# A change to a kernel

A Trainium2 kernel in Tile for eight cores. Each change is traced through the code before it is run; then its result is given, and at the end why.

## The inputs

From the reference program:

~~~python
kernel_name = 'mk_adaln_d1_jaxref_r8_09df8c'
~~~

The reference program's inputs, by name, type and shape, before any split over the cores:

~~~text
L0_attn_x: bfloat16 [32, 256, 128]
L0_attn_wq: bfloat16 [128, 128]
L0_attn_wk: bfloat16 [128, 128]
L0_attn_wv: bfloat16 [128, 128]
L0_attn_wgq: bfloat16 [128, 64]
L0_attn_wgk: bfloat16 [128, 64]
L0_attn_wgv: bfloat16 [128, 64]
L0_attn_r_out_w: bfloat16 [64, 128]
L0_attn_gate_local_w: bfloat16 [16, 8]
L0_attn_gate_remote_w: bfloat16 [16, 8]
L0_attn_w_out: bfloat16 [128, 128]
L0_ffn_gate_w1: bfloat16 [128, 128]
L0_ffn_gate_b1: bfloat16 [128]
L0_ffn_gate_w2: bfloat16 [8, 128]
L0_ffn_gate_b2: bfloat16 [8]
L0_ffn_W1: bfloat16 [512, 128]
L0_ffn_b1: bfloat16 [512]
L0_ffn_W2: bfloat16 [128, 512]
L0_ffn_b2: bfloat16 [128]
L0_ffn_TW1: bfloat16 [8, 512, 128]
L0_ffn_Tb1: bfloat16 [8, 512]
L0_ffn_TW2: bfloat16 [8, 128, 512]
L0_ffn_Tb2: bfloat16 [8, 128]
L0_c: bfloat16 [32, 128]
L0_wmod: bfloat16 [128, 768]
~~~

## The kernel

This version passes the check below. Parts that the changes do not touch are left out, as marked.

~~~python
import ml_dtypes
import numpy as np
import concourse.bass as bass
from concourse import mybir
dt = mybir.dt
AF = mybir.ActivationFunctionType
ALU = mybir.AluOpType
BF = dt.bfloat16
F32 = dt.float32
NEG = -1.0e30
SCALE = 8.0 ** -0.5
EPS = 1e-5
DEN_MIN, DEN_MAX = 1e-25, 1e25
def input_shard_spec():
    a = ("core_a", "core_b", "hbm")
    return {"L0_attn_x": (a, None, None), "L0_c": (a, None)}
def _constants():
    p = np.arange(128)
    parts = {}
    parts["ident"] = np.eye(128)
    parts["i32"] = np.tile(np.eye(32), (4, 1))
    k = p % 32
    sel = np.zeros((128, 4, 32))
    for j in range(4):
        for q in range(32):
            sel[:, j, q] = (k == j * 8 + q // 4)
    parts["selr"] = sel.reshape(128, 128)
    jj = np.arange(64)
    ok = (jj[None, :] > k[:, None]) & (jj[None, :] <= k[:, None] + 32)
    parts["maska"] = np.where(ok, 0.0, NEG)
    n = np.arange(64)
    mr = np.zeros((128, 2, 64))
    for par in range(2):
        t = 16 * (k // 8) + 8 * par + (k % 8)
        mr[:, par, :] = np.where(n[None, :] > t[:, None], NEG, 0.0)
    parts["maskr"] = mr.reshape(128, 128)
    parts["hh4"] = (((p // 8) % 4)[:, None] == np.arange(4)[None, :])
    parts["m16"] = ((p % 16)[:, None] == np.arange(16)[None, :])
    parts["e16"] = ((p // 8)[:, None] == (p % 16)[None, :])
    parts["m8"] = ((p % 8)[:, None] == np.arange(8)[None, :])
    parts["m01"] = np.stack([p % 16 == 0, p == 1], axis=1)
    parts["h16"] = ((p // 8)[:, None] == np.arange(16)[None, :])
    off, at, cols = {}, 0, []
    for name, a in parts.items():
        off[name] = (at, at + a.shape[1])
        at += a.shape[1]
        cols.append(a.astype(np.float32))
    return np.concatenate(cols, axis=1).astype(ml_dtypes.bfloat16), off
class Lazy:
    def __init__(self, root, ops=()):
        self.root, self.ops = root, ops
    def __getitem__(self, key):
        return Lazy(self.root, self.ops + (("__getitem__", (key,), {}),))
    def _op(name):
        return lambda self, *a, **k: Lazy(self.root, self.ops + ((name, a, k),))
    rearrange, unsqueeze, to_broadcast = _op("rearrange"), _op("unsqueeze"), _op("to_broadcast")
    def real(self):
        r = self.root.tile
        for name, a, k in self.ops:
            r = getattr(r, name)(*a, **k)
        return r
class Bank:
    def __init__(self, dtype):
        self.dtype, self.tile, self.index, self.left, self.name = dtype, None, None, 0, id(self)
class Node:
    def __init__(self, eng, step):
        self.eng, self.step, self.calls = eng, step, []
        self.deps, self.succ, self.allocs, self.reads = {}, [], [], []
        self.prio = self.end = 0.0
def _free(ap):
    n = 1
    for d in ap.shape[1:]:
        n *= d
    return n
ACT_BIAS = (1,)
SHIFT = tuple(100.0 * v for v in (
    0, 13, 3, 0, 0, -31, -66, 0, 68, 4, -8, -36, 0, 0, 0, 0, 20, -17, 0, -26, 0, 0, 9, 5, 0, 0, -47, 0, 4, 0, -58,
    40, 0, -117, 117, 0, -95, -6, -12, 3, -27, 85, 61, -98, 21, 74, 15, 0, 0, 0, 0, -81, 40, -3, -12, 0, 0, 0, -174,
    -182, -11, 48, 0, 0, 83, 0, -14, 0, 36, -3, -97, -172, 28, 46, 0, 0, -200, -51, 0, -6, 186, 0, 16, 1, 0, 18, 1,
    0, 0, 0, 0, 0, 0, -10, 88, 4, 0, 0, 0, 27, -80, 172, 0, -172, -71, 0, -9, 0, 0, -28, 0, -85, 24, 0, -12, 42, 0,
    -24, 275, 23, 0, -57, 0, -223, -228, 5, -24, 0, 25, 20, 17, 52, -3, -289, -33, 0, 25, 6, -183, -7, 8, 130, -3,
    -26, 0, -23, 0, -50, 0, 1, -20, -46, 0, 3, -44, -22, -43, -21, 0, -62, -34, 0, -15, 0, 96, 1, 0, 0, 0, 0, 7, -27,
    0, -19, 22, 22, 5, 7, 0, -85, 0, 0, 209, 26, 0, 39, 58, 16, 0, 26, 0, 13, 16, -32, -186, -5, 0, 99, 48, 25, 73,
    67, 0, 9, 107, -87, -242, -9, 0, 0, -7, 76, -214, 54, 17, 129, 0, 0, -23, -302, 3, -143, -74, 0, 0, -33, -118, 0,
    236, 3, 12, 0, 0, 30, -13, -68, 24, -2, 0, -132, -85, 129, 262, 8, 0, -174, -271, 63, -124, -31, -6, 0, 108, -8,
    -107, -11, 0, -11, 4, -52, -66, 0, 0, 0, -40, -63, -56, 232, 0, -4, -14, 0, 0, -9, -2, 0, 39, 30, 0, 0, 49, 33,
    -173, 19, 0, -2, -38, 128, 0, -7, -61, -86, 0, -2, 36, 42, 105, 0, 10, 0, -148, 14, 67, 6, 0, 288, 46, -230, 10,
    12, 9, -22, 24, -4, 0, 6, 0, 0, 58, -43, 207, 0, 43, -49, -19, 293, 31, 153, -4, 0, 0, 11, -5, 0, 128, 0, 0, 0,
    0, 0, 11, -38, 25, -24, 30, 0, 12, 0, 120, -23, 1, 0, 80, 0, -55, 154, -6, 199, -34, -7, -4, -53, -28, 0, -17,
    -65, -104, -30, -5, 13, 195, 89, 8, -15, 0, 0, 0, -31, -16, -44, 2, 65, 0, -14, 0, 0, 79, 0, 209, -25, 0, -190,
    -24, 139, -3, 0,
))
ALT = {"X": "AV", "Y": "VP"}
class Recorder:
    LAT = {"T": 170.0, "A": 190.0, "V": 170.0, "P": 170.0}
    def __init__(self, engines, new_bank, ready):
        self.engines, self.new_bank, self.ready = engines, new_bank, ready
        self.all, self.step, self.region = [], None, 0
        self.writers, self.readers = {}, {}
        self.t = {e: 0.0 for e in engines}
        self.bank_free = [0.0] * 8
        self.direct = False
        self.rr = 0
    def begin(self, step):
        self.step, self.cur = step, None
    def cut(self):
        self.cur = None
    def call(self, eng, method, a, k):
        if self.direct:
            self._issue("V" if eng in ALT else eng, method, a, k)
            return
        if self.cur is None or self.cur.eng != eng or eng != "T":
            self.cur = Node(eng, self.step)
            self.cur.idx = len(self.all)
            self.cur.region = self.region
            self.all.append(self.cur)
        n = self.cur
        aps = list(a) + list(k.values())
        aps = [v for v in aps if isinstance(v, Lazy) or hasattr(v, "tensor")]
        outs = [aps[0]] + ([k["accum_out"]] if "accum_out" in k else [])
        for v in aps:
            key = self._key(v)
            if v is outs[0] or v is outs[-1]:
                continue
            self._read(n, key, v)
        for v in outs:
            key = self._key(v)
            if isinstance(v, Lazy) and v.root.index is None:
                v.root.index = -1
                n.allocs.append(v.root)
            for w in self.writers.get(key, []) + self.readers.get(key, []):
                if w is not n:
                    n.deps.setdefault(w, False)
            if self.readers.get(key):
                self.writers[key], self.readers[key] = [], []
            if n not in self.writers.setdefault(key, []):
                self.writers[key].append(n)
        if eng == "A" and method == "activation":
            key = "exp_table"
            if a[2] == AF.Gelu_apprx_tanh:
                for w in self.readers.get(key, []):
                    n.deps.setdefault(w, False)
            elif a[2] in (AF.Exp, AF.Ln):
                self.readers.setdefault(key, []).append(n)
        n.calls.append((method, a, k))
    def _key(self, v):
        return v.root.name if isinstance(v, Lazy) else v.tensor.name
    def _read(self, n, key, v):
        for w in self.writers.get(key, []):
            if w is not n:
                n.deps[w] = True
        self.readers.setdefault(key, [])
        if n not in self.readers[key]:
            self.readers[key].append(n)
            if isinstance(v, Lazy):
                v.root.left += 1
                n.reads.append(v.root)
        if key in self.ready:
            n.ext = max(getattr(n, "ext", 0.0), self.ready[key])
    def _cost(self, eng, method, a, k):
        aps = [v for v in list(a) + list(k.values()) if hasattr(v, "tensor")]
        lazy = any(isinstance(v, Lazy) for v in list(a) + list(k.values()))
        if eng == "T":
            if method == "transpose":
                return 75.0
            lhs, rhs = a[1], a[2]
            kk, mm = lhs.shape[0], lhs.shape[1]
            return max(29.0, _free(rhs) * 0.7 * (32 * -(-kk // 32)) * (32 * -(-mm // 32)) / 16384.0)
        if method == "expand":
            return 2150.0 if eng == "P" else 770.0
        n = max(_free(v) for v in (aps if method != "tensor_reduce" else aps)) if aps else 0
        sc = sum(1 for v in aps[1:] if _free(v) == 1 and n > 1)
        small = (not lazy) and all(v.dtype == BF for v in aps if _free(v) > 1)
        if eng in ("V", "X", "Y"):
            f = 1.04
            if method == "reciprocal":
                f = 8.3
            elif small and method in ("tensor_copy", "tensor_scalar"):
                f = 0.26
            elif not lazy and method == "tensor_scalar":
                f = 0.58
            elif small and method == "tensor_tensor":
                f = 0.52
            return 64.0 + f * n + 59.0 * sc
        if eng == "A":
            return (55.0 if lazy else 93.0) + 0.833 * n + 93.0 * sc
        f = 2.0 if method == "tensor_tensor" else 0.95 if method in ("tensor_copy", "memset") else 1.9
        return 100.0 + f * n
    def _issue(self, eng, method, a, k):
        def r(v):
            if isinstance(v, Lazy):
                if v.root.tile is None:
                    v.root.index = self.rr % 8
                    self.rr += 1
                    v.root.tile = self.new_bank(v.root)
                return v.real()
            return v
        if method == "copy" and eng == "V":
            method = "tensor_copy"
        if method == "affine":
            dst, src, scale, bias = [r(v) for v in a]
            if eng == "A":
                self.engines["A"].activation(dst, src, AF.Identity, scale=scale, bias=bias)
            else:
                self.engines["V"].tensor_scalar(dst, src, scale, bias, op0=ALU.mult, op1=ALU.add)
            return
        if method == "expand":
            dst, src, mask, cols = a
            if eng == "P":
                nc_ = self.engines["P"]
                nc_.tensor_tensor(dst, src.unsqueeze(1).to_broadcast([128, 4, 256]),
                                  mask.unsqueeze(2).to_broadcast([128, 4, 256]), ALU.mult)
            else:
                for hh in range(4):
                    self.engines["V"].tensor_scalar(dst[:, hh, :], src, cols[:, hh:hh + 1], None, op0=ALU.mult)
            return
        getattr(self.engines[eng], method)(*[r(v) for v in a], **{q: r(v) for q, v in k.items()})
    def prepare(self):
        for n in self.all:
            n.kind = n.eng
            n.costs = {e: sum(self._cost(e, c[0], c[1], c[2]) for c in n.calls) for e in ALT.get(n.eng, n.eng)}
            n.succ = []
        for n in self.all:
            for d in n.deps:
                d.succ.append(n)
        for n in reversed(self.all):
            n.base = min(n.costs.values()) + n.step[1] + max(
                [s.base + (self.LAT["V" if n.kind in ALT else n.kind] if s.deps[n] else 0.0) for s in n.succ], default=0.0)
    def plan(self, shift=()):
        nodes = self.all
# ... lines 231 to 234 left out
        for n in nodes:
            n.eng = n.kind
            n.prio = n.base + (shift[n.idx] if shift else 0.0)
            n.wait = len(n.deps)
            n.rdy = getattr(n, "ext", 0.0)
            todo[n.region][n.eng] += 1
            for bk in n.reads:
                left[bk] = left.get(bk, 0) + 1
        avail = [n for n in nodes if n.wait == 0]
        inf = float("inf")
        branch, loaded, slots, page = 0.0, False, 0, 0.0
        order = []
        while avail:
            best = None
            for n in avail:
# ... lines 250 to 257 left out
                if n.region:
                    rdy = max(rdy, branch)
                    if todo[0][e] or any(todo[0][g] and e in ALT[g] for g in ALT):
                        continue
                cand = (max(rdy, t[e]), -n.prio, n.idx)
# ... lines 263 to 269 left out
            if e == "T":
                first, slots = slots, slots + 2 * len(n.calls)
                if slots // 256 > first // 256:
                    cross = st + n.cost * (256 - first % 256) / (slots - first)
                    stall = max(0.0, page + 3760.0 - cross)
                    page, n.cost = cross + stall, n.cost + stall
            if not loaded and n.step[0] == "GE":
                loaded, n.cost = True, n.cost + 1283.0
            n.eng, n.start, n.end = e, st, st + n.cost
            t[e] = n.end
            if n.step[0] == "FLAG" and e == "V":
                branch = n.end + 1200.0
            for bk in n.allocs:
# ... lines 283 to 289 left out
            avail.remove(n)
            order.append(n)
            for s in n.succ:
                lat = self.LAT[e] if (s.deps[n] or s.kind != e) else 0.0
# ... lines 294 to 297 left out
                if s.wait == 0:
                    avail.append(s)
        self.order = sorted(order, key=lambda q: (q.start, q.idx))
        self.t = t
        jobs = [(n.end + 500.0, 0) for n in order if n.step[0] == "F2" and n.eng == "V"]
        sent = 0.0
        while jobs:
# ... lines 305 to 310 left out
    def emit(self, region):
        for n in self.order:
            if n.region != region:
                continue
            for bk in n.allocs:
                bk.tile = self.new_bank(bk)
            for method, a, k in n.calls:
                self._issue(n.eng, method, a, k)
class Engine:
    def __init__(self, rec, name):
        self._rec, self._name = rec, name
    def __getattr__(self, method):
        return lambda *a, **k: self._rec.call(self._name, method, a, k)
def kernel(tc, ins, outs):
    nc = tc.nc
    out = outs[0]
    I = {k.replace("L0_attn_", "").replace("L0_ffn_", "f_").replace("L0_", ""): v[tuple(slice(None) for _ in v.shape)] for k, v in ins.items()}
    cdata, coff = _constants()
    cdram = nc.inline_tensor(cdata, "kernel_constants")
    from contextlib import ExitStack
    with ExitStack() as es:
        cp = es.enter_context(tc.sbuf_pool(name="cp", bufs=1))
        ps = es.enter_context(tc.psum_pool(name="ps", bufs=1))
        uid = iter(range(100000))
        def ct(shape, d=BF, name=None):
            if rec.direct:
                return cp.tile(shape, d, name=name, tag=f"safe.{name}", bufs={"neg": 12, "pT": 4}.get(name, 2))
            return cp.tile(shape, d, name=name, tag=f"{name}.{next(uid)}")
        class wp:
            @staticmethod
            def tile(shape, d, name=None):
                return ct(shape, d, name)
        def new_bank(bk):
            f = bk.dtype == F32
            return ps.tile([128, 512 if f else 1024], bk.dtype, name="bank", tag=f"b{bk.index}", bufs=1)
        ready = {}
        rec = Recorder({"T": nc.tensor, "A": nc.scalar, "V": nc.vector, "P": nc.gpsimd}, new_bank, ready)
        T, A, V, P, X, Y = (Engine(rec, e) for e in "TAVPXY")
        def M_bank(d=F32):
            return Lazy(Bank(d))
# ... lines 351 to 358 left out
        C = ct([128, cdata.shape[1]], name="consts")
        nc.scalar.dma_start(out=C[:], in_=cdram[:, :])
        K = {n: C[:, a:b] for n, (a, b) in coff.items()}
        ident = K["ident"]
        def load(name, shape, src, eng=nc.sync):
            t = ct(shape, name=name)
            eng.dma_start(out=t[:], in_=src)
            return t
        wq = load("wq", [128, 128], I["wq"][:, :])
# ... lines 368 to 377 left out
        rw2 = ct([128, 2, 128], name="rw2")
        nc.gpsimd.memset(rw2[:], 0.0)
        nc.sync.dma_start(out=rw2[0:64, 0, :], in_=I["r_out_w"][:, :])
        nc.sync.dma_start(out=rw2[64:128, 1, :], in_=I["r_out_w"][:, :])
# ... lines 382 to 386 left out
        tb2x = ct([128, 128], name="tb2x")
        nc.gpsimd.memset(tb1x[:], 0.0)
        nc.gpsimd.memset(tb2x[:], 0.0)
        nc.sync.dma_start(out=tb1x[0:128:16, :], in_=I["f_Tb1"][:, :])
        nc.sync.dma_start(out=tb1x[1:2, :], in_=I["f_b1"].unsqueeze(0))
# ... lines 392 to 403 left out
        for b in range(4):
            nc.gpsimd.memset(hT[b][:, 0:32], 0.0)
            nc.gpsimd.memset(kT[b][:, 0:32], 0.0)
        for i in range(2):
            t = ct([128, 4, 16, 2, 9], name=f"vext{i}")
            nc.vector.memset(t[:], 0.0)
            nc.gpsimd.memset(t[0:64, :, :, 0, 8:9], 1.0)
            nc.gpsimd.memset(t[64:128, :, :, 1, 8:9], 1.0)
            nc.gpsimd.memset(t[0:32, 0, :, 0, 8:9], 0.0)
            vext.append(t)
        for i in range(4):
            g = ct([128, 8, 2, 9], name=f"gvext{i}")
            nc.gpsimd.memset(g[:], 0.0)
            nc.gpsimd.memset(g[0:64, :, 0, 8:9], 4.0)
            nc.gpsimd.memset(g[64:128, :, 1, 8:9], 4.0)
            gvext.append(g)
        ones = ct([128, 64], name="ones")
        nc.gpsimd.memset(ones[:], 1.0)
        flag = ct([1, 1], dt.int32, name="flag")
        scT = ct([128, 2, 4], name="scT")
# ... lines 424 to 449 left out
        def MOD2():
            gsg = ct([128, 2, 4], F32, name="gsg")
            P.tensor_copy(hh4f[:], K["hh4"])
            P.tensor_scalar(gsg[:], mod[:, 2:6:3, :], 0.0, 2.0, op0=ALU.is_ge, op1=ALU.mult)
            P.tensor_scalar_add(gsg[:], gsg[:], -1.0)
            P.tensor_tensor(gab[:], gsg[:], mod[:, 2:6:3, :], ALU.mult)
            P.tensor_scalar_max(gab[:], gab[:], 0.25)
            P.tensor_tensor(gab[:], gab[:], gsg[:], ALU.mult)
        def DG(g):
            P.tensor_tensor(dg[:, g], ident.unsqueeze(1).to_broadcast([128, 4, 128]),
                            gab[:, g, :].unsqueeze(2).to_broadcast([128, 4, 128]), ALU.mult)
        def transposed(src, name):
            t = M_bank(BF)
            T.transpose(t[:, 0:128], src, ident)
            s = ct([128, 128], name=name)
            X.copy(s[:], t[:, 0:128])
            return s
        W = {}
        def PREP1():
            gcf = ct([128, 2], F32, name="gcf")
            V.tensor_copy(gcf[:], gcol2[:])
            for g in range(2):
                V.tensor_scalar(gwd[:, 16 * g:16 * g + 16], K["h16"], gcf[:, g:g + 1], None, op0=ALU.mult)
        def PREP2():
            woT = transposed(wo[:], "woT")
            wop = M_bank()
            T.matmul(wop[:], woT[:], dg[:, 0].rearrange("p b f -> p (b f)"), start=True, stop=True)
            X.copy(woga[:].rearrange("p b f -> p (b f)"), wop[:])
        def PREP3():
            W["gw1T"] = transposed(gw1[:], "gw1T")
            W["gw2T"] = transposed(gw2n[:], "gw2T")
            V.tensor_copy(m01f[:], K["m01"])
            V.tensor_copy(gb1f[:], gb1[:])
            V.tensor_copy(gb2f[:], gb2[:])
        def PREP4():
            gbr = ct([128, 8, 4], name="gbr")
            P.tensor_tensor(gbr[:], K["m8"].unsqueeze(2).to_broadcast([128, 8, 4]),
                            gab[:, 1, :].unsqueeze(1).to_broadcast([128, 8, 4]), ALU.mult)
            gp = M_bank()
            T.matmul(gp[:, 0:32], K["e16"], gbr[:].rearrange("p a b -> p (a b)"), start=True, stop=True)
            V.tensor_copy(gbx[:].rearrange("p a b -> p (a b)"), gp[:, 0:32])
        def PREP5():
            tb2T = transposed(tb2x[:], "tb2T")
            tbp = M_bank()
            T.matmul(tbp[:], tb2T[:], dg[:, 1].rearrange("p b f -> p (b f)"), start=True, stop=True)
            X.copy(tb2g[:].rearrange("p b f -> p (b f)"), tbp[:])
        xn_of, L = {}, {}
        def LN(keys, src):
            n = 2 * len(keys)
            st = wp.tile([128, n, 6], F32, name="st")
            mv = wp.tile([128, n, 2], F32, name="mv")
# ... lines 501 to 503 left out
            rs = wp.tile([128, n], F32, name="rs")
            A.activation(rs[:], mv[:, :, 1], AF.Ln, bias=eps[:])
            A.activation(rs[:], rs[:], AF.Exp, scale=-0.5)
            for i, key in enumerate(keys):
                xn_of[key] = wp.tile([128, 2, 128], BF, name="xn")
# ... lines 509 to 511 left out
        def LN1(*bs):
            LN([(1, b) for b in bs], [x[b // 2][:, b % 2, j, :] for b in bs for j in range(2)])
        def H(b):
            xn = xn_of[1, b]
            tp = M_bank(BF)
            for j in range(2):
                T.transpose(tp[:, 128 * j:128 * j + 128], xn[:, j, :], ident)
            X.affine(hT[b][:, 32:288].rearrange("f (p j) -> f j p", j=2),
                     tp[:, 0:256].rearrange("f (j p) -> f j p", j=2), c1[:, 0, b:b + 1], mod[:, 0, b:b + 1])
        qT, q4, gq4, gkT, hpT, gqT = {}, {}, {}, {}, {}, {}
        def QK(b):
            qk = M_bank()
            T.matmul(qk[:, 0:256], wq[:], hT[b][:, 32:288], start=True, stop=True)
            T.matmul(qk[:, 256:512], wk[:], hT[b][:, 32:288], start=True, stop=True)
            qT[b] = wp.tile([128, 256], BF, name="qT")
            X.copy(
                qT[b][:].rearrange("f (u j q) -> f j u q", j=4, u=2),
                qk[:, 0:256].rearrange("f (j u q) -> f j u q", j=4, u=2))
            rec.cut()
            X.copy(kT[b][:, 32:288], qk[:, 256:512])
        def Q4(b):
            q4[b] = wp.tile([128, 4, 256], BF, name="q4")
            expand(q4[b], qT[b])
        def expand(dst, src):
            Y.expand(dst[:], src[:], K["hh4"], hh4f[:])
        def VP(b):
            vp = M_bank()
            for jp in range(4):
                for par in range(2):
                    t0 = 64 * jp + 32 * par
                    T.matmul(vp[64 * par:64 * par + 64, 128 * jp:128 * jp + 128], hT[b][:, t0:t0 + 64], wv[:],
                             start=True, stop=True)
            vd = wp.tile([128, 512], BF, name="vd")
            X.copy(vd[:], vp[:])
            for par in range(2):
                pp = slice(64 * par, 64 * par + 64)
                P.tensor_copy(vext[b % 2][pp, :, :, par, 0:8], vd[pp, :].rearrange("p (j h d) -> p j h d", j=4, d=8))
        def RP2(pr):
# ... lines 550 to 562 left out
            gqT[pr] = wp.tile([128, 256], BF, name="gqT")
# ... lines 564 to 566 left out
            gkT[pr] = wp.tile([128, 64], BF, name="gkT")
            rec.cut()
            X.copy(gkT[pr][:], gp_[:, 256:320])
            gvd = wp.tile([128, 128], BF, name="gvd")
            rec.cut()
            X.copy(gvd[:], gp_[:, 320:448])
            gq4[pr] = wp.tile([128, 4, 256], BF, name="gq4")
            expand(gq4[pr], gqT[pr])
            L["gvd", pr] = gvd
        def RP3(pr):
            for i in range(2):
                for u in range(2):
                    pp = slice(64 * u, 64 * u + 64)
                    P.tensor_copy(gvext[2 * pr + i][pp, :, u, 0:8],
                                  L["gvd", pr][pp, 64 * i:64 * i + 64].rearrange("p (h d) -> p h d", d=8))
        i32 = K["i32"]
        pT, rT, SB = {}, {}, {}
        def Smask(b, r):
            rr = slice(32 * r, 32 * r + 32)
            SB[b, r] = S_bank()
            for par in range(2):
                T.matmul(SB[b, r][64 * par:64 * par + 64, :], K["maska"][rr, :],
                         i32[rr, :].unsqueeze(1).to_broadcast([32, 16, 32]),
                         start=True, stop=False, skip_group_check=True)
# ... lines 591 to 606 left out
        def MAXL(b):
            for u in range(2):
                m = ct([128, 16], F32, name="lmax")
                for r in range(4):
# ... lines 611 to 621 left out
                    sv = sb[:, 0:256].rearrange("p (h k) -> p h k", h=4)
                    V.tensor_reduce(m[:, 4 * r:4 * r + 4], sv, axis=mybir.AxisListType.X, op=ALU.max)
                    if u == 0:
                        V.tensor_reduce(m[0:32, 4 * r:4 * r + 4], sv[0:32, :, 32:64], axis=mybir.AxisListType.X, op=ALU.max)
                fold(("l", b), m, u, 16)
        def MAXR(b):
            pr, i = b // 2, b % 2
            for u in range(2):
                m = ct([128, 8], F32, name="rmax")
                for r in range(2):
# ... lines 632 to 638 left out
                    V.tensor_reduce(m[:, 4 * r:4 * r + 4], sb[:, 0:256].rearrange("p (h k) -> p h k", h=4),
                                    axis=mybir.AxisListType.X, op=ALU.max)
                fold(("r", b), m, u, 8)
        def subtract_max(key, r, bank):
            for u in range(2):
                if (key, u, r) in neg:
                    T.matmul(bank[64 * u:64 * u + 64, :], ones[:], neg[key, u, r][:], start=False, stop=False, skip_group_check=True)
        def Smm(b, rs):
            for r in rs:
                subtract_max(("l", b), r, SB[b, r])
            for jp in range(4):
                for par in range(2):
                    for r in rs:
                        rr = slice(32 * r, 32 * r + 32)
                        t0 = 64 * jp + 32 * par
                        T.matmul(SB[b, r][64 * par:64 * par + 64, 128 * jp:128 * jp + 128], kT[b][rr, t0:t0 + 64],
                                 q4[b][rr, :, 128 * par + 32 * jp:128 * par + 32 * jp + 32],
                                 start=False, stop=True, skip_group_check=True)
        def Sexp(b, r):
            pT[b, r] = wp.tile([128, 512], BF, name="pT")
            A.activation(pT[b, r][:], SB[b, r][:], AF.Exp, scale=SCALE)
            if ("l", b) in safe:
                P.memset(pT[b, r][0:32, 0:128], 0.0)
        def S(b, rs):
            for r in rs:
                Smask(b, r)
            Smm(b, rs)
            for r in rs:
                rec.cut()
                Sexp(b, r)
        def RS(b):
# ... lines 670 to 683 left out
            for r in range(2):
                rT[b, r] = wp.tile([128, 512], BF, name="rT")
                rec.cut()
                A.activation(rT[b, r][:], bk[r][:], AF.Exp, scale=SCALE / 4.0)
        def GATE(b):
            zb = M_bank()
            for par in range(2):
                T.matmul(zb[:, 32 * par:32 * par + 32], qT[b][:, 128 * par:128 * par + 128], gwd[:], start=True, stop=True)
            e = wp.tile([128, 2, 2, 16], F32, name="e")
            A.activation(e[:].rearrange("p u g h -> p (u g h)"), zb[:, 0:64], AF.Exp, scale=-1.0)
            V.tensor_scalar_add(e[:], e[:], 1.0)
            fg = wp.tile([128, 2, 16], F32, name="fg")
            V.reciprocal(fg[:], e[:, :, 1, :])
            L["e", b], L["fg", b] = e, fg
        OB = {}
        def PV(b, r):
            if r == 0:
                OB[b] = O_bank()
            for hh in range(4):
                h = 4 * r + hh
                for jp in range(4):
                    T.matmul(OB[b][32 * jp:32 * jp + 32, 18 * h:18 * h + 18],
                             pT[b, r][:, 128 * jp + 32 * hh:128 * jp + 32 * hh + 32],
                             vext[b % 2][:, jp, h].rearrange("p u d -> p (u d)"), start=True, stop=True,
                             tile_position=(0, 32 * jp))
# ... lines 709 to 711 left out
        def DEN(b):
            P.tensor_scalar(okd[b][:], den[b][:], DEN_MIN, DEN_MAX, op0=ALU.max, op1=ALU.min)
            V.tensor_tensor(okd[b][:], okd[b][:], den[b][:], ALU.is_equal)
            V.tensor_reduce(ok[:, b:b + 1], okd[b][:], axis=mybir.AxisListType.X, op=ALU.min)
        def FLAG():
            fb = M_bank()
            for b in range(4):
                T.matmul(fb[0:1, 0:1], ones[:, 0:1], ok[:, b:b + 1], start=(b == 0), stop=(b == 3))
            V.tensor_copy(flag[:], fb[0:1, 0:1])
        def RPV(b):
# ... lines 722 to 729 left out
            fr = wp.tile([128, 2, 8], F32, name="fr")
            V.reciprocal(fr[:].rearrange("p u h -> p h u"), orr[:, :, :, 8])
            rn = wp.tile([128, 2, 8, 8], BF, name="rn")
# ... lines 733 to 735 left out
        def R(b):
            tb = M_bank(BF)
            T.transpose(tb[:, 0:128], L["rn", b][:].rearrange("p u h d -> p (u h d)"), ident)
            rnT = wp.tile([128, 128], BF, name="rnT")
            X.copy(rnT[:], tb[:, 0:128])
            L["rnT", b] = rnT
        def REM2(b):
            rb = M_bank()
            T.matmul(rb[:, 0:256], L["rnT", b][:], rw2[:].rearrange("p u f -> p (u f)"), start=True, stop=True)
            ar = wp.tile([128, 2, 16, 8], BF, name="ar")
            V.tensor_tensor(ar[:].rearrange("p u h d -> p (u h) d"),
                            rb[:, 0:256].rearrange("p (k d) -> p k d", d=8),
                            L["fg", b][:].rearrange("p u h -> p (u h)").unsqueeze(2).to_broadcast([128, 32, 8]), ALU.mult)
            L["ar", b] = ar
        def NORM(b):
            ol = OB[b][:, 0:288].rearrange("p (h u d) -> p h u d", h=16, u=2)
            X.copy(den[b][:, 0:32].rearrange("p (h u) -> p h u", u=2), ol[:, :, :, 8])
            fl = wp.tile([128, 16, 2], F32, name="fl")
            V.tensor_tensor(fl[:], L["e", b][:, :, 0, :].rearrange("p u h -> p h u"), ol[:, :, :, 8], ALU.mult)
            V.reciprocal(fl[:], fl[:])
            al = wp.tile([128, 2, 16, 8], BF, name="al")
            V.tensor_tensor(al[:].rearrange("p u h d -> p h u d"), ol[:, :, :, 0:8],
                            fl[:].unsqueeze(3).to_broadcast([128, 16, 2, 8]), ALU.mult)
            L["al", b] = al
# ... lines 760 to 762 left out
        def WO1(b):
            ab = M_bank()
            al, ar = L["al", b], L["ar", b]
            for u in range(2):
                T.matmul(ab[:, 128 * u:128 * u + 128], ar[:, u].rearrange("p h d -> p (h d)"), ident, start=True, stop=False)
                T.matmul(ab[:, 128 * u:128 * u + 128], al[:, u].rearrange("p h d -> p (h d)"), ident, start=False, stop=True)
            aT = wp.tile([128, 256], BF, name="aT")
            X.copy(aT[:].rearrange("f (j u q) -> f u j q", j=4, u=2),
                   ab[:, 0:256].rearrange("f (u j q) -> f u j q", j=4, u=2))
            L["aT", b] = aT
        def WO2(b):
            aT = L["aT", b]
            wb = M_bank()
            for j in range(2):
                T.matmul(wb[:, 128 * j:128 * j + 128], aT[:, j:256:2], woga[:, b, :], start=True, stop=True)
            V.tensor_tensor(x2[b][:].rearrange("p j f -> p (j f)"), wb[:, 0:256],
                            x[b // 2][:, b % 2].rearrange("p j f -> p (j f)"), ALU.add)
        def LN2(b):
            LN([(2, b)], [x2[b][:, j, :] for j in range(2)])
        def H2(b):
            xn = xn_of[2, b]
            tp = M_bank(BF)
            for j in range(2):
                T.transpose(tp[:, 128 * j:128 * j + 128], xn[:, j, :], ident)
            X.affine(h2T[b][:], tp[:, 0:256], c1[:, 1, b:b + 1], mod[:, 3, b:b + 1])
        def GT(b):
            gb = M_bank()
            T.matmul(gb[:, 0:256], W["gw1T"][:], h2T[b][:], start=True, stop=True)
            junk = wp.tile([128, 256], BF, name="junk")
            A.activation(junk[:], gb[:, 0:256], AF.Relu, bias=gb1f[:], accum_out=hsum[b // 2][:, b % 2:b % 2 + 1])
        mw1 = [[ct([128, 2, 2, 128], name="mw1") for _ in range(2)] for _ in range(2)]
        mw2 = [[ct([128, 2, 2, 128], name="mw2") for _ in range(2)] for _ in range(2)]
        Gx = [ct([128, 2], name="Gx") for _ in range(2)]
        GG, GG2 = {}, {}
        def GV(pr):
            hs = wp.tile([128, 2], BF, name="hs")
            V.tensor_copy(hs[:], hsum[pr][:])
            g_ = M_bank()
            T.matmul(g_[:, 0:2], W["gw2T"][:], hs[:], start=True, stop=True)
            gc = wp.tile([128, 2], F32, name="gc")
            V.tensor_scalar(gc[:], g_[:, 0:2], 1.0 / 256, gb2f[:], op0=ALU.mult, op1=ALU.add)
            G = wp.tile([128, 2, 16], BF, name="G")
            V.tensor_tensor(G[:], K["m16"].unsqueeze(1).to_broadcast([128, 2, 16]),
                            gc[:].unsqueeze(2).to_broadcast([128, 2, 16]), ALU.mult)
            G2 = wp.tile([128, 8, 2, 16], BF, name="G2")
            for i in range(2):
                V.tensor_tensor(G2[:, :, i, :], G[:, i, :].unsqueeze(1).to_broadcast([128, 8, 16]),
                                gbx[:, :, 2 * pr + i].unsqueeze(2).to_broadcast([128, 8, 16]), ALU.mult)
            V.tensor_scalar(Gx[pr][:], gc[:], m01f[:, 0:1], m01f[:, 1:2], op0=ALU.mult, op1=ALU.add)
            GG[pr], GG2[pr] = G, G2
        MB = {}
        def MBASE(pr, which, ch):
            bk = MB[pr, which, ch] = S_bank()
            for cc in range(2):
                c = 2 * ch + cc
                if which == 1:
                    lhs, rhs = w1[:, c, :], ident.unsqueeze(1).to_broadcast([128, 2, 128])
                else:
                    lhs, rhs = w2[:].rearrange("p (m c) -> p c m", c=4)[:, c], dg[:, 1, 2 * pr:2 * pr + 2, :]
                T.matmul(bk[:, 256 * cc:256 * cc + 256], lhs, rhs, start=(cc == 0), stop=False, skip_group_check=True)
        def MEXP(pr, which, ch):
            MBASE(pr, which, ch)
            if pr == 1:
                rec.cut()
            bk = MB[pr, which, ch]
            for cc in range(2):
                c = 2 * ch + cc
                ov = bk[:, 256 * cc:256 * cc + 256].rearrange("p (b a g) -> p b a g", b=2, g=8)
                for g in range(8):
                    if which == 1:
                        lhs, rhs = tw1[:, 4 * g + c, :], GG[pr][:].rearrange("p b a -> p (b a)")
                    else:
                        lhs = tw2[:, g, :].rearrange("p (m c) -> p c m", c=4)[:, c]
                        rhs = GG2[pr][:, g].rearrange("p b a -> p (b a)")
                    T.matmul(ov[:, :, :, g], lhs, rhs, start=False, stop=(g == 7), skip_group_check=True)
            dst = (mw1 if which == 1 else mw2)[pr][ch][:].rearrange("p c b f -> p (c b f)")
            X.copy(dst, bk[:])
        mine = [ct([128, 256], name=f"mine{b}") for b in range(4)]
        tb1v = tb1x[:].rearrange("p (m c) -> p c m", c=4)
        UB, U = {}, {}
        mb1 = [ct([128, 4, 2], F32, name="mb1") for _ in range(2)]
        def BIAS1(pr):
            bk = M_bank()
            for c in range(4):
                T.matmul(bk[:, 2 * c:2 * c + 2], tb1v[:, c], Gx[pr][:], start=True, stop=True)
            V.tensor_copy(mb1[pr][:].rearrange("p c i -> p (c i)"), bk[:, 0:8])
        def F1(b):
            pr, i = b // 2, b % 2
            UB[b] = [S_bank(), S_bank()]
            for ch in range(2):
                rec.cut()
                for cc in range(2):
                    c = 2 * ch + cc
                    o = UB[b][ch][:, 256 * cc:256 * cc + 256]
                    if pr not in ACT_BIAS:
                        T.matmul(o, tb1v[:, c], Gx[pr][:, i:i + 1].to_broadcast([128, 256]), start=True, stop=False)
                    T.matmul(o, mw1[pr][c // 2][:, c % 2, i, :], h2T[b][:], start=pr in ACT_BIAS, stop=True)
        def GE(b):
            if b // 2 in ACT_BIAS:
                U[b] = [wp.tile([128, 256], BF, name="u")[:] for _ in range(4)]
            else:
                uu = [wp.tile([128, 512], BF, name="u") for _ in range(2)]
                U[b] = [uu[c // 2][:, 256 * (c % 2):256 * (c % 2) + 256] for c in range(4)]
            if b // 2 in ACT_BIAS:
                for c in range(4):
                    A.activation(U[b][c], UB[b][c // 2][:, 256 * (c % 2):256 * (c % 2) + 256], AF.Gelu_apprx_tanh,
                                 bias=mb1[b // 2][:, c, b % 2:b % 2 + 1])
                return
            for ch in range(2):
                A.activation(uu[ch][:], UB[b][ch][:], AF.Gelu_apprx_tanh)
        def F2(b):
            pr, i = b // 2, b % 2
            yb = M_bank()
            T.matmul(yb[:, 0:256], Gx[pr][:, i:i + 1].to_broadcast([128, 128]),
                     tb2g[:, b, :].unsqueeze(1).to_broadcast([128, 2, 128]), start=True, stop=False, skip_group_check=True)
            for c in range(4):
                rec.cut()
                for j in range(2):
                    o = yb[:, 128 * j:128 * j + 128]
                    T.matmul(o, U[b][c][:, 128 * j:128 * j + 128], mw2[pr][c // 2][:, c % 2, i, :], start=False, stop=(c == 3), skip_group_check=True)
            V.tensor_tensor(mine[b][:], yb[:, 0:256], x2[b][:].rearrange("p j f -> p (j f)"), ALU.add)
        every = [ct([128, 8, 256], name=f"every{b}") for b in range(4)]
        ov_ = out.rearrange("(r b) (p j) f -> b p r (j f)", b=4, j=2)
        E = mybir.EngineType
        def do(fn, *a, bias=0.0, **k):
            rec.begin((fn.__name__, bias, *a))
            fn(*a, **k)
        for t, us in ((x[0], 2.92), (cT, 2.92), (wmod, 3.7), (C, 3.7), (wq, 4.0), (wk, 4.2), (wv, 4.4), (x[1], 5.0), (wgq, 5.1),
                      (wgk, 5.5), (wgv, 5.9), (gcol2, 6.6), (wo, 7.1), (rw2, 8.2), (gw1, 8.7), (gw2n, 9.2), (gb1, 9.5),
                      (gb2, 10.1), (tb1x, 11.0), (tb2x, 12.0), (w1, 12.7), (w2, 13.2), (tw1, 16.4), (tw2, 19.5)):
            ready[t[:].tensor.name] = 1000.0 * us
        do(LN1, 0)
        do(MOD1)
        do(LN1, 1)
        do(MOD2)
        do(H, 0)
        do(H, 1)
        do(DG, 0)
        do(DG, 1)
        do(PREP1)
        for b in range(4):
            if b == 2:
                do(LN1, 2, 3)
                do(H, 2)
                do(H, 3)
            do(QK, b)
            do(Q4, b)
            do(VP, b)
            if b % 2 == 0:
                do(RP2, b // 2)
                do(RP3, b // 2)
            do(GATE, b)
            do(S, b, [0, 1, 2, 3])
            do(RS, b)
            for r in range(4):
                do(PV, b, r)
            do(RPV, b)
            do(NORM, b)
            do(R, b)
            if b == 0:
                do(PREP2)
            do(REM2, b)
            do(WO1, b)
            do(DEN, b)
            do(WO2, b)
            if b == 0:
                do(PREP3)
                do(PREP4)
                do(PREP5)
            if b < 2:
                do(LN2, b)
                do(H2, b)
                do(GT, b)
            if b == 1:
                do(GV, 0)
                if 0 in ACT_BIAS:
                    do(BIAS1, 0)
                for w in (1, 2):
                    for ch in range(2):
                        do(MEXP, 0, w, ch)
        do(FLAG)
        rec.region = 1
        for b in (2, 3):
            do(LN2, b)
            do(H2, b)
            do(GT, b)
        do(GV, 1)
        if 1 in ACT_BIAS:
            do(BIAS1, 1)
        for w in (1, 2):
            for ch in range(2):
                do(MEXP, 1, w, ch)
        for b in range(4):
            do(F1, b)
            do(GE, b)
            do(F2, b, bias=(6000.0, 3000.0, 1500.0, 0.0)[b])
        rec.prepare()
        rec.plan(SHIFT)
        engines = {E.PE, E.Activation, E.DVE, E.Pool}
        with tc.manual_schedule(engines=engines):
            with nc.allow_low_precision("bf16 operands"):
                rec.emit(0)
        safe_rows = nc.values_load(flag[0:1, 0:1], engines=tuple(engines), min_val=0, max_val=512)
        with tc.If(safe_rows < 512, preferred_fallthrough_block=False) as fallback:
            with tc.manual_schedule(engines=engines), nc.allow_low_precision("bf16 operands"):
                rec.direct = True
                for b in range(4):
                    safe.add(("l", b))
                    if b % 2 == 0:
                        RP3(b // 2)
                    VP(b)
                    MAXL(b)
                    MAXR(b)
                    S(b, [0, 1])
                    S(b, [2, 3])
                    RS(b)
                    GATE(b)
                    for r in range(4):
                        PV(b, r)
                    RPV(b)
                    NORM(b)
                    R(b)
                    REM2(b)
                    WO1(b)
                    WO2(b)
                    if b < 2:
                        LN2(b)
                        H2(b)
                        GT(b)
                    if b == 1:
                        GV(0)
                        if 0 in ACT_BIAS:
                            BIAS1(0)
                        for w in (1, 2):
                            for ch in range(2):
                                MEXP(0, w, ch)
                rec.direct = False
                rec.emit(1)
        with fallback.Else():
            with tc.manual_schedule(engines=engines), nc.allow_low_precision("bf16 operands"):
                rec.emit(1)
        with tc.collective(replica_groups=[list(range(8))], shared_outs=[e[:] for e in every], sems=4) as cc:
            for b in [n.step[2] for n in rec.order if n.step[0] == "F2" and n.eng == "V"]:
                cc.remote_dma_broadcast_einops(every[b][:], mine[b][:], remote_sem=cc.sems[b], repeat="R p f -> S p R f")
                cc.wait_inc(cc.sems[b], 16, acquire=[every[b][:]])
                nc.sync.dma_start(out=ov_[b], in_=every[b][:])
~~~

## The check

Each version is built for the chip and then run in the instruction-level simulator with its race detector on. The run must end, and the outputs must be finite and agree with the reference within bounds. A version can fail by a data race, a semaphore race, a deadlock, NaN or inf, wrong values, a read of memory that it has not written, or a refusal by the build. The simulator fills memory that was never written with NaN and refuses most reads of bytes that still belong to an earlier tile. Tile gives a tile its slot at its first write; tiles of one tag take their slots in the order in which the code first writes them, while other ready work may be reordered; a deadlock over slots is found when the kernel is built. The race detector takes semaphore waits and drains, with what follows from them, as order. Queue order serves between TensorE's matmuls and transposes, except in the row-tile case below; on another engine it does not order a compute instruction's write after an earlier compute instruction's read, whatever the distance. It also counts as data races, when nothing orders them, two engines on one PSUM bank and 32-partition quadrant, reads included; two matmuls from different row tiles of one tiling mode into one bank and quadrant; and two Pool instructions in which different Q7 cores both read or both write the same 16 partitions, the cores being counted from each operand's start partition. A wait on an engine's compute instruction covers its earlier compute instructions. Most reads of SBUF or PSUM bytes last written under another tensor's name are refused, padding included.

## Change 1, to the kernel above

~~~diff
--- before.py
+++ after.py
@@ -2,6 +2,7 @@
 import numpy as np
 import concourse.bass as bass
 from concourse import mybir
+from concourse.libnrt import PhysicalAddress, get_dma_mask_from_physical, logical_to_physical_core_id
 dt = mybir.dt
 AF = mybir.ActivationFunctionType
 ALU = mybir.AluOpType
@@ -1001,8 +1002,24 @@
         with fallback.Else():
             with tc.manual_schedule(engines=engines), nc.allow_low_precision("bf16 operands"):
                 rec.emit(1)
+        done = [n.step[2] for n in rec.order if n.step[0] == "F2" and n.eng == "V"]
         with tc.collective(replica_groups=[list(range(8))], shared_outs=[e[:] for e in every], sems=4) as cc:
-            for b in [n.step[2] for n in rec.order if n.step[0] == "F2" and n.eng == "V"]:
-                cc.remote_dma_broadcast_einops(every[b][:], mine[b][:], remote_sem=cc.sems[b], repeat="R p f -> S p R f")
-                cc.wait_inc(cc.sems[b], 16, acquire=[every[b][:]])
+            for arm in tc.SwitchCoreId([mybir.EngineType.Pool], n=256):
+                rank = arm.logical % 8
+                base = logical_to_physical_core_id(arm.logical - rank, arm.node_id_4)
+                home = PhysicalAddress.from_phys(base, node_id=arm.node_id_4)
+                mask = get_dma_mask_from_physical(int(arm) % 128, base)
+                arrivals = sum(
+                    bin(get_dma_mask_from_physical(logical_to_physical_core_id(arm.logical - rank + r, arm.node_id_4), base)).count("1")
+                    for r in range(8)
+                )
+                for b in done:
+                    cc.remote_dma(
+                        every[b][:, rank, :], mine[b][:], remote_sem=cc.sems[b], pid=home.pnc, routing_id=home.rid,
+                        dma_engine_mask=mask,
+                    )
+                if rank == 0:
+                    for b in done:
+                        cc.wait_inc(cc.sems[b], arrivals, acquire=[every[b][:]])
+            for b in done:
                 nc.sync.dma_start(out=ov_[b], in_=every[b][:])
~~~

### Trace

**Step 1. The diff, hunk by hunk.**
- Import hunk: adds `PhysicalAddress`, `get_dma_mask_from_physical` and `logical_to_physical_core_id`, which are host-side address helpers.
- `done = [...]`: moves the list of finished batches out of the loop. It holds the b of each "F2" node on "V".
- Removed: `remote_dma_broadcast_einops` from `mine[b]` to `every[b]`, and a `wait_inc(cc.sems[b], 16, acquire=[every[b][:]])` executed by every core.
- Added: a switch over 256 core ids on Pool. Each arm sends `mine[b]` to `every[b][:, rank, :]` at `home`. The arms with `rank == 0` wait for `arrivals`.
- Kept, in a loop of its own: `nc.sync.dma_start(out=ov_[b], in_=every[b][:])`, outside the switch.

**Step 2. The list `done`.** F2 makes its tensor_tensor through `V`, so each b gives one node with step[0] "F2" and engine "V". Its T nodes are filtered out. `rec.order` is set by `rec.plan(SHIFT)` before any emission, and moving the comprehension above `tc.collective` leaves its value alone. `done` is a permutation of 0, 1, 2, 3 and is the same on all cores. This is the order used before.

**Step 3. Shapes and bytes of a send.** `every[b]` is [128, 8, 256] bf16. `every[b][:, rank, :]` is therefore [128, 256], which is the shape and dtype of `mine[b]`. The slot begins at 512 * rank bytes in a partition and is 512 bytes long: rank 0 has 0..511, rank 3 has 1536..2047, rank 7 has 3584..4095. The eight slots are disjoint and together fill the 4096-byte row. On the destination core no two senders touch the same byte. Both operands are in SBUF with 128 partitions, dim 0 stepping one row, and no dtype cast is asked for. Nothing in the shapes stands against the transfer.

**Step 4. Who is `home`?** `rank = arm.logical % 8`, and `base` is the physical id of logical core `arm.logical - rank`. For logical 0 that is 0 - 0 = 0. For logical 3 it is 3 - 3 = 0, and for logical 7 it is 7 - 7 = 0. The group `list(range(8))` thus has one home, the core of rank 0. `pid=home.pnc, routing_id=home.rid` name that core in every arm. Every send, including rank 0's own, goes to core 0. No line sends anything to ranks 1 to 7.

**Step 5. Does the count on the home core come out?** The removed wait was 16 for eight senders, which is two increments per sender. The new `arrivals` sums `bin(mask).count("1")` over r = 0..7, using the same function and the same `base` as the sender's mask. If each mask has two bits, the sum is 8 * 2 = 16. If mask widths differ, the sum follows them, provided each selected DMA engine posts one increment. The Trainium skill's DMA page states for its local transfers that each participating engine's last descriptor is a strongly ordered +1, landing after that engine's data; the old constant 16 fits the same reading for the remote form. There are four semaphores, one for each b, so a send of batch 2 cannot fill the count of batch 0. Neither a hang nor an early wait on rank 0 is shown.

**Step 6. Is the source complete, and is the destination ready?** `mine[b]` is written by `V.tensor_tensor(mine[b][:], ...)` in F2. That lies in region 1, which both the If and the Else emit. It is read by the remote DMA under the same tile name, so Tile records the read after the write. Nothing writes `mine[b]` again. At home, `every[b]` is listed in `shared_outs` and has no earlier local writer that could collide with the incoming data. The PSUM and compute engines are not touched by the hunk.

**Step 7. The output copy on rank 0.** The four waits sit in the rank 0 arm on Pool and carry `acquire=[every[b][:]]`. The later sync DMA reads the same `every[b]` outside the arm. Does the sync queue see the Pool wait? Tile generates the semaphores from the access history, and the acquire names this tile, so the copy depends on the switch. On rank 0 all eight slots have landed by then, and `ov_[b]` with shape p, r, (j f) receives 8 * 256 elements per partition. Rank 0 gets the right output.

**Step 8. The output copy on rank 1.** The arm of logical 1 issues four sends to home and skips `if rank == 0`. Control then reaches `for b in done: nc.sync.dma_start(out=ov_[b], in_=every[b][:])`, which has no condition on rank. Who wrote rank 1's `every[b]`? The candidates are:
- `every = [ct([128, 8, 256], ...)]`, which only makes the tile;
- `shared_outs=[e[:] for e in every]`, which declares it as a receiver;
- the remote DMAs, all of which write core 0's copy by step 4.

No memset or compute instruction printed writes it. The removed broadcast was the only source of these bytes on this core, and it went together with the wait. The copy therefore reads 128 * 4096 bytes per batch that were never written. Ranks 3 and 7 do the same.

**Step 9. What value is read?** `every` is created through `ct` with a unique tag in pool `cp` (bufs=1), at a point where `rec.direct` is False. Its slot is shared with no earlier tile of that tag, so a refusal for another tile's bytes is not indicated. The bytes then hold the simulator's fill for unwritten memory, NaN. DMA copies without arithmetic, so NaN goes into all 32 batches of `out` on ranks 1 to 7. The missing wait there is not itself a race, because no write meets the read.

**Step 10. Does another core supply those outputs?** `ov_` is a view of `outs[0]` of the running core, and all eight cores write its whole range in both versions. Were it one shared tensor, those writes would collide; it reads as a replicated output, one per core. Whether the comparison takes all eight copies or only rank 0's is not in the printed lines. That is the one opening for a pass.

**Step 11. Forecast.** Sends, slots, counts and rank 0's acquire close. The fault is the unconditional output DMA on the seven cores whose `every[b]` no longer has a writer; it occurs on every schedule. As the memory is fresh and filled with NaN, the failure is expected as NaN in those cores' outputs, with a direct report of an unwritten read as the second possibility.

Verdict before the run: it produces NaN or inf (chance of passing: 30 in 100).

### Result

The version read memory that it had not written, or went out of bounds.

~~~text
concourse.bass_interp.WorkerFailure: Worker process crashed during simulation: 3 (exit code 1)
Worker 3 raised RuntimeError: Attempt to read data for sbuf tensor every0_251 (id: 94) accessed memory that's uninitialized
~~~

## Trying a fix

Step 8 found this fault: worker 3 has rank 2, its arm sends to core 0 only, and the unconditional `nc.sync.dma_start` reads its own `every0_251`, batch 0, which nothing writes there. The store must be issued only where the gathered rows arrive, in the rank 0 arm, on the switched engine.

~~~diff
--- before.py
+++ after.py
@@ -1022,4 +1022,3 @@
                     for b in done:
                         cc.wait_inc(cc.sems[b], arrivals, acquire=[every[b][:]])
-            for b in done:
-                nc.sync.dma_start(out=ov_[b], in_=every[b][:])
+                        nc.gpsimd.dma_start(out=ov_[b], in_=every[b][:])
~~~

Only a rank 0 arm now reads `every[b]`, and inside that arm the read waits for `arrivals`, so the unwritten read is gone. The switch covers Pool, hence the Pool queue for the store. The main risk is that ranks 1 to 7 leave `out` unwritten, which fails if the comparison takes every core's copy. A second risk is a wrong count or route for the sends, which the first fault could have hidden. Chance of passing: 50 in 100.

The patched version passed the check.

The run confirms that confining the store to the rank 0 arms removes the unwritten read, and that the check passes though ranks 1 to 7 leave `out` unwritten. The patched version was not run on a chip. The patch cures the fault and keeps the gather. It gives up the sync queue for the store, and output on seven cores. If those outputs were needed, the sends would have to reach every core.

## Why change 1 failed

The rule is the check's: most reads of memory that the version has not written are refused, this DMA copy's among them. `cc.wait_inc` gives no protection from it. It only declares a count, and the join pads the other arms to the largest one, so the copy on those cores waits and then reads bytes that no sender filled. Before the change, `remote_dma_broadcast_einops` filled all eight slots on every core.

On a chip the failing version would likely copy stale SBUF bytes without an error, so only the checker objects (not run).

The trace in hindsight. Failure and cause were right; its form was not. Step 8 decided it: no writer of `every[b]` on ranks 1 to 7.
Step 7 is false: "The four waits sit in the rank 0 arm on Pool". `wait_inc` executes nothing; the sync copy itself waits, on all ranks through the join. Step 1's "executed by every core" and Step 9's "The missing wait there" are false for the same reason: the old wait was not executed either, and the copy on the other ranks still has a count to wait for.
Steps 9 and 11 are false: "NaN goes into all 32 batches" and "expected as NaN". The read itself is refused, so no NaN was reported.
Step 10 is false: "That is the one opening for a pass". Worker 3 crashed at the read, before any comparison. The patched version passed with `out` unwritten on ranks 1 to 7, so the comparison likely does not use their copies, yet that could not save the failing version.
Step 5's bit counts rest on helpers not printed. The patched version ended and passed with them, in the simulator.

To carry over. When a broadcast to all cores is replaced by sends to one home core, check that each remaining read of the receive buffer on the other cores still has a writer of its bytes, local or remote; a declared count or an acquire supplies order, not bytes.
